# A change to a kernel

A Trainium2 kernel in raw Bass. Each change is traced through the code before it is run; then its result is given, and at the end why.

## The inputs

From the reference program:

~~~python
kernel_name = 'mk_adaln_d1_jaxref_r8_b235f4'
_drawn_inputs = setup_inputs
def setup_inputs(seed: int=0):
    np.random.seed(seed)
    _w = jnp.asarray
    def _L0_attn_setup():
        import jax, jax.numpy as jnp
        import numpy as np
        DIM = 128
        HEADS = 16
        DIM_HEAD = 64
        key = jax.random.key(seed)
        ks = jax.random.split(key, 6)
        inner = HEADS * DIM_HEAD
        s = lambda fan_in: 1.0 / np.sqrt(fan_in)
        return {'x': jax.random.normal(ks[0], (4, 512, DIM), dtype=jnp.float32), 'W_qkv': jax.random.normal(ks[1], (DIM, inner * 3), dtype=jnp.float32) * s(DIM), 'W_f': jax.random.normal(ks[2], (DIM_HEAD, DIM_HEAD), dtype=jnp.float32) * s(DIM_HEAD), 'b_f': jax.random.normal(ks[3], (DIM_HEAD,), dtype=jnp.float32) * 0.01, 'W_out': jax.random.normal(ks[4], (inner, DIM), dtype=jnp.float32) * s(inner), 'b_out': jax.random.normal(ks[5], (DIM,), dtype=jnp.float32) * 0.01}
    _L0_attn_in = _L0_attn_setup()
    def _L0_ffn_setup():
        import jax, jax.numpy as jnp
        import numpy as np
        D_MODEL = 128
        D_FFN = 256
        N_EXPERTS = 8
        TOP_K = 2
        B, S = (2, 256)
        LN_EPS = 1e-05
        key = jax.random.key(seed)
        ks = jax.random.split(key, 6)
        scale = 0.02
        x = jax.random.normal(ks[0], (B, S, D_MODEL), dtype=jnp.float32)
        w_router = jax.random.normal(ks[1], (N_EXPERTS, D_MODEL), dtype=jnp.float32) * scale
        w_gate = jax.random.normal(ks[2], (N_EXPERTS, D_FFN, D_MODEL), dtype=jnp.float32) * scale
        w_up = jax.random.normal(ks[3], (N_EXPERTS, D_FFN, D_MODEL), dtype=jnp.float32) * scale
        w_down = jax.random.normal(ks[4], (N_EXPERTS, D_MODEL, D_FFN), dtype=jnp.float32) * scale
        ln_gamma = jnp.ones((D_MODEL,), dtype=jnp.float32)
        ln_beta = jnp.zeros((D_MODEL,), dtype=jnp.float32)
        return {'x': x, 'w_router': w_router, 'w_gate': w_gate, 'w_up': w_up, 'w_down': w_down, 'ln_gamma': ln_gamma, 'ln_beta': ln_beta}
    _L0_ffn_in = _L0_ffn_setup()
    _L0_c = _w((lambda *s: np.random.randn(*s).astype(np.float32) * 0.05)(4, 128))
    _L0_wmod = _w((lambda *s: np.random.randn(*s).astype(np.float32) * 0.05)(128, 6 * 128) * 128 ** (-0.5))
    _d = {'L0_attn_x': _L0_attn_in['x'], 'L0_attn_W_qkv': _L0_attn_in['W_qkv'], 'L0_attn_W_f': _L0_attn_in['W_f'], 'L0_attn_b_f': _L0_attn_in['b_f'], 'L0_attn_W_out': _L0_attn_in['W_out'], 'L0_attn_b_out': _L0_attn_in['b_out'], 'L0_ffn_w_router': _L0_ffn_in['w_router'], 'L0_ffn_w_gate': _L0_ffn_in['w_gate'], 'L0_ffn_w_up': _L0_ffn_in['w_up'], 'L0_ffn_w_down': _L0_ffn_in['w_down'], 'L0_ffn_ln_gamma': _L0_ffn_in['ln_gamma'], 'L0_ffn_ln_beta': _L0_ffn_in['ln_beta'], 'L0_c': _L0_c, 'L0_wmod': _L0_wmod}
    _x0 = _d['L0_attn_x']
    _d['L0_attn_x'] = jax.random.normal(jax.random.fold_in(jax.random.key(seed), 1), (4, 1024, 128), dtype=_x0.dtype)
    del _x0
    return _d
def setup_inputs(seed=0):
    import zlib
    import numpy as np
    out = dict(_drawn_inputs(seed))
    spreads = {'L0_ffn_ln_gamma': (1.0, 0.2), 'L0_ffn_ln_beta': (0.0, 0.324)}
    factors = {'L0_attn_W_f': 3.586, 'L0_attn_b_f': 8.0, 'L0_attn_b_out': 4.715}
    for name, (base, spread) in spreads.items():
        noise = np.random.default_rng([zlib.crc32(name.encode()), seed]).standard_normal(out[name].shape)
        drawn = base * np.exp(spread * noise) if base else spread * noise
        out[name] = jnp.asarray(drawn.astype(out[name].dtype))
    for name, factor in factors.items():
        out[name] = (out[name] * factor).astype(out[name].dtype)
    return out
~~~

## The kernel

This version passes the check below. Parts that the changes do not touch are left out, as marked.

~~~python
from contextlib import ExitStack
import concourse.bass as bass
from concourse import mybir
ALU = mybir.AluOpType
ACT = mybir.ActivationFunctionType
F32 = mybir.dt.float32
F32R = mybir.dt.float32r
BF16 = mybir.dt.bfloat16
U32 = mybir.dt.uint32
AX_X = mybir.AxisListType.X
P = 128
def build_block(nc, x, wqkv, wf, bf, wout, bout, wrouter, wgate, wup, wdown, gamma, beta, cond, wmod, out):
    B, N, C = x.shape
    D = wf.shape[0]
    INNER = wout.shape[0]
    H = INNER // D
    E, F, _ = wgate.shape
    T = N // P
    G = T // 4
    NJ = INNER // P
    S = (2 * N + E * (P - 1)) // P
    NQ = (S + 3) // 4
    EPS = 1e-5
    BIG = 3.0e38
    assert C == P and D == 64 and H == 2 * NJ and F == 2 * P and T == 8 and E == 8 and G == 2
    ctx = ExitStack()
    with ctx:
# ... lines 28 to 31 left out
        ident = sb("ident", [P, P])
# ... lines 33 to 35 left out
        sel = sb("sel", [P, NJ, P], F32R)
        head_mask = sb("head_mask", [P, NJ, H])
        iota_e = sb("iota_e", [P, T, E])
        step128 = sb("step128", [P, E, T])
        before = sb("before", [P, E, E])
        iota_s = sb("iota_s", [P, S, E])
        neg_half = sb("neg_half", [P, T])
        nothing = sb("nothing", [P, 1])
        wqk_hi = sb("wqk_hi", [P, 2, INNER], F32R)
        wqk_lo = sb("wqk_lo", [P, 2, INNER], F32R)
        vo = sb("vo", [P, H, P])
# ... lines 47 to 57 left out
        q_act = sb("q_act", [P, G, NJ, 4 * P])
        flat = q_act[:, :, :, :].rearrange("p g j n -> p (g j n)")
# ... lines 60 to 62 left out
        hs = sb("hs", [P, S, P])
        y_sb = hs
# ... lines 65 to 81 left out
        ks_bd = sb("ks_bd", [P, NJ, H])
        m_sb = sb("m_sb", [P, NJ, P])
        norm_sb = sb("norm_sb", [H, 4 * P])
        recip_in = sb("recip_in", [P, 4, H])
        recip = sb("recip", [P, 4, 2 * 32])
        r_parts = sb("r_parts", [P, G, 4 * P], F32R)
        c_b = gt_sb[:, 0:B * P].rearrange("p (b c) -> p b c", c=P)
        qn = arena_a[:, 0:INNER].rearrange("p (a n) -> p a n", a=2)
        at_sb = arena_a[:, INNER:2 * INNER].rearrange("p (a n) -> p a n", a=2)
# ... lines 91 to 93 left out
        x2 = arena_t[:, INNER:2 * INNER].rearrange("p (t c) -> p t c", c=P)
# ... lines 95 to 117 left out
        passed = sb("passed", [P, S, E])
        owner = sb("owner", [P, S])
        owner_i = sb("owner_i", [P, 2, S], U32)
# ... lines 121 to 138 left out
        hs_end = flat[:, 4096:4096 + S * P].rearrange("p (s c) -> p s c", c=P)
        bank = [ctx.enter_context(nc.psum_tensor(f"bank{i}", [P, 512], F32)) for i in range(8)]
        rows_in = nc.dram_tensor("rows_in", [S * P, P], F32, kind="Internal").ap()
        rows_out = nc.dram_tensor("rows_out", [S * P, P], F32, kind="Internal").ap()
# ... lines 143 to 152 left out
        names = """x_in x_used var1 rstd1 var2 rstd2 var3 rstd3 h_ready w_ready ht_full ht_act ht_dve k_full k_biased k_relu
            g_done k_added q_full q_ready gt_copied ksum_full ks_ready m_full m_copied norm_full norm_copied normt_full
            r_ready rt_full r_hi r_lo rb_full qn_ready out_done at_copied att_full ga_ready x2_ready h2_ready h2t_full
            h2t_copied logit_full gap_ready tanh_done picks_ready rank_full owner_ready route_ready scattered ft_full
            ft_hi ft_lo gu_full silu_done hid_ready hidt_full hidt_copied y_full y_copied y_stored y1_weighed y_taken
            res_ready stored""".split()
        sm = {n: sem(n) for n in names}
# ... lines 160 to 165 left out
        def quad(q):
            return range(4 * q, min(4 * q + 4, S))
        block = ctx.enter_context(nc.Block())
        @block.sync
        def _(sp):
# ... lines 171 to 184 left out
            for row, src in ((bf_row, bf), (gamma_row, gamma), (beta_row, beta)):
                sp.dma_start(row[:, :], src.partition_broadcast(P)).then_inc(in_rows, 16)
            sp.dma_start(bout_col[:, :], bout.rearrange("(e a) -> e a", a=1)).then_inc(in_rows, 16)
            sp.wait_ge(zeroed, 3)
            sp.dma_start(rows_in.rearrange("(s p) c -> p s c", p=P), hs[:, :, :]).then_inc(sm["stored"], 16)
# ... lines 190 to 200 left out
            def store_rows(b):
                for q in range(NQ):
                    n = len(quad(q))
                    sp.wait_ge(sm["y_copied"], b * S + 4 * q + n)
# ... lines 205 to 214 left out
            def step(b, prev):
                sp.wait_ge(sm["x2_ready"], prev * G + G)
                load_x(b + 1)
                load_rows(prev, hs)
# ... lines 219 to 228 left out
            load_rows(B - 2, hs)
# ... lines 230 to 238 left out
        def _(pool):
# ... lines 240 to 248 left out
            pool.memset(hs[:, :, :], 0.0).then_inc(zeroed, 1)
            pool.memset(ident[:, :], 0.0)
# ... lines 251 to 260 left out
            select(ident[:, :], ALU.not_equal, 1.0, 0, [[-1, P]], 1)
            select(lower_bf[:, :], ALU.is_gt, 0.0, 0, [[1, P]], -1)
            sel_v = sel_f[:, :, :].rearrange("p j (s e) -> p j s e", s=2)
            for base in (0, -32):
                select(sel_v, ALU.not_equal, 1.0, base, [[-2, NJ], [-1, 2], [0, D]], 1)
            for s in range(2):
                select(head_mask[s * D:(s + 1) * D, :, :], ALU.not_equal, 1.0, -s, [[-2, NJ], [1, H]], 0)
# ... lines 268 to 272 left out
            link(pool.iota(iota_s[:, :, :], [[1, S], [0, E]], base=0, channel_multiplier=0,
                           allow_small_or_imprecise_dtypes=True))
            pool.memset(ones_col[:, :], 1.0).then_inc(const_ready, 1)
            pool.wait_ge(sm["stored"], 16)
            def rsqrt(k, b):
                _, _, var_e, rstd = norm_of[k]
                pool.wait_ge(sm[f"var{k}"], b + 1)
                pool.tensor_tensor(rstd[:, :], var_e[:, :], neg_half[:, :], ALU.pow).then_inc(sm[f"rstd{k}"], 1)
            def hold(name, value):
# ... lines 282 to 291 stand in the diff
                        pool.wait_ge(sm["k_added"], b * (T - 1) + t - 1)
                    pool.tensor_tensor(k_sum[:, :], kf[:, 0, :] if t == 1 else k_sum[:, :], kf[:, t % 2, :],
                                       ALU.add).then_inc(sm["k_added"], 1)
            def scatter(b, end=0):
                if not (isinstance(b, int) and b == 0):
                    pool.wait_ge(held, 2 * B - 3 if end else b * 2)
                hold("route_ready", b + 1)
                for t in range(T):
                    for k in range(2):
                        at = slots_i[:, end, k * T + t:k * T + t + 1]
                        pool.indirect_dma_start(out=rows_in, out_offset=bass.IndirectOffsetOnAxis(at, 0),
                                                in_=h2[:, t, :], in_offset=None).then_inc(sm["scattered"], 16)
            def gather(b, end=0):
                pool.wait_ge(held, 2 * B - 1 if end else (2 * B - 2 if isinstance(b, int) else b * 2 + 1))
                hold("y_stored", b * (16 * NQ) + 16 * NQ)
                for t in range(T):
                    for k, y_k in enumerate((y1, y2)):
                        at = slots_i[:, end, k * T + t:k * T + t + 1]
# ... lines 310 to 312 left out
            rsqrt(1, 0)
            sum_keys(0)
            rsqrt(1, 1)
            sum_keys(1, 0)
            scatter(0)
            with pool.Fori(1, B - 1) as b:
                rsqrt(1, b + 1)
                gather(b - 1)
                sum_keys(b + 1, b, b - 1)
                scatter(b)
            rsqrt(2, B - 1)
# ... lines 324 to 330 stand in the diff
        def _(act):
            act.dma_start(c_nat[:, :], cond).then_inc(in_cond, 16)
            act.dma_start(wmod_sb[:, :], wmod).then_inc(in_cond, 16)
            act.dma_start(wr_nat[:, :], wrouter).then_inc(in_cond, 16)
            job = [0]
            def evac(dst):
                act.wait_ge(su_full, job[0] + 1)
                src = bank[job[0] % 8][:, 0:512]
                act.activation(dst, src, ACT.Copy).then_inc(su_act, 1)
                job[0] += 1
            act.wait_ge(su_full, 1)
            act.activation(wr_t[:, :], bank[0][:, 0:E], ACT.Copy)
            act.activation(c_t[:, :], bank[0][:, 16:16 + B], ACT.Silu).then_inc(su_act, 1)
            act.wait_ge(su_act, 1)
            for b in range(B):
                act.activation(c_b[:, b, :], c_t[:, b:b + 1].to_broadcast([P, P]), ACT.Copy).then_inc(c_wide, 1)
            job[0] = 1
            act.wait_ge(su_full, 2)
            act.activation(ga_col[:, :, 0], bank[1][:, 0:B], ACT.Copy).then_inc(su_act, 1)
# ... lines 350 to 352 left out
            for k in range(2 * B):
                half = mod[:, (k // 2) * 768 + (k % 2) * 384:(k // 2) * 768 + (k % 2) * 384 + 384]
                act.wait_ge(su_full, job[0] + 1)
                act.activation(half, bank[job[0] % 8][:, 0:384], ACT.Copy).then_inc(su_act, 1)
# ... lines 357 to 365 left out
            def transposed(b):
                for g in range(G):
                    act.wait_ge(sm["ht_full"], b * G + g + 1)
                    act.activation(ht_hi[:, g * 512:g * 512 + 512], bank[g][:, :], ACT.Copy).then_inc(sm["ht_act"], 1)
            def keys(b, routed=None):
                for i in range(2 * T):
                    act.wait_ge(sm["k_biased"], b * 2 * T + i + 1)
                    half = kf[:, (i // 2) % 2, (i % 2) * 512:(i % 2) * 512 + 512]
                    act.activation(half, half, ACT.Relu).then_inc(sm["k_relu"], 1)
                    if routed is not None and i == 2 * 4 + 1:
                        tokens_copied(routed)
                    if routed is not None and i == 2 * 6 + 1:
                        gap_tanh(routed)
            def tokens_copied(b):
                for g in range(G):
                    act.wait_ge(sm["h2t_full"], b * G + g + 1)
                    act.activation(h2t[:, g * 512:g * 512 + 512], bank[6 + g][:, :], ACT.Copy
                                   ).then_inc(sm["h2t_copied"], 1)
            def gap_tanh(b):
                act.wait_ge(sm["gap_ready"], b + 1)
                act.activation(th[:, :], gap[:, :], ACT.Tanh, scale=0.5).then_inc(sm["tanh_done"], 1)
            def q_relu(b, g):
                for j in range(NJ):
                    i = NJ * g + j
                    act.wait_ge(sm["q_full"], b * G * NJ + i + 1)
                    act.activation(q_act[:, g, j, :], bank[Z[i % 3]][:, :], ACT.Relu, bias=bf_col[:, 0:1]
# ... lines 392 to 398 stand in the diff
            def queries(b, combined=None):
                act.wait_ge(sm["g_done"], b * T + T)
                if combined is not None:
                    act.wait_ge(sm["res_ready"], combined + 1)
                for k in range(2):
                    act.activation(gt_sb[:, k * 512:k * 512 + 512], bank[2 + k][:, :], ACT.Copy
                                   ).then_inc(sm["gt_copied"], 1)
                q_relu(b, 0)
                for k in range(4):
                    act.wait_ge(sm["m_full"], b * 4 + k + 1)
                    mb = bank[MB[k]][:, :].rearrange("p (a s d) -> p a s d", a=2, s=2)
                    act.activation(m_sb[0:D, 2 * k:2 * k + 2, :], mb[0:D, :, 0, :], ACT.Copy)
                    act.activation(m_sb[D:P, 2 * k:2 * k + 2, :], mb[D:P, :, 1, :], ACT.Copy
                                   ).then_inc(sm["m_copied"], 1)
# ... lines 413 to 420 stand in the diff
                    if q >= 2:
                        act.wait_ge(sm["gu_full"], b * S + 4 * q - 4)
                    act.activation(hst_hi[:, q % 2, 0:w], bank[FT][:, 0:w], ACT.Copy).then_inc(sm["ft_hi"], 1)
                fhi(0)
                for i in range(S + 1):
                    if i < S:
                        if i % 4 == 0 and i // 4 + 1 < NQ:
                            fhi(i // 4 + 1)
                        act.wait_ge(sm["gu_full"], b * S + i + 1)
                        if i >= 2:
                            act.wait_ge(sm["hid_ready"], b * S + i - 1)
                        act.activation(gate[:, i % 2, :], bank[i % 2][:, 0:F], ACT.Silu).then_inc(sm["silu_done"], 1)
                    if i >= 1:
                        act.wait_ge(sm["hidt_full"], b * S + i)
                        if i >= 3:
# ... lines 436 to 441 stand in the diff
                        gap_tanh(routed)
                    if combined is not None and i == 12:
                        for g in range(G):
                            weigh(combined, g)
            def weigh(b, g, end=0):
                act.wait_ge(sm["w_ready"], b + 1)
                act.wait_ge(gathered[g], b * (16 * T) + 16 * T)
                for t in range(4 * g, 4 * g + 4):
# ... lines 450 to 478 stand in the diff
            act.wait_ge(sm["res_ready"], B - 1)
            for g in range(G):
                weigh(B - 1, g, 1)
        @block.vector
        def _(dve):
            n = [0]
            def link(ins):
# ... lines 486 to 492 left out
            def statistics(k, src):
                stats, mv, var_e, _ = norm_of[k]
                for t in range(T):
                    ins = dve.bn_stats(stats[:, t, :], src[:, t, :])
# ... lines 497 to 501 left out
            def normalise(k, b, dst, src):
                _, mv, _, rstd = norm_of[k]
                dve.wait_ge(sm[f"rstd{k}"], b + 1)
                for t in range(T):
                    ins = dve.tensor_scalar(dst[:, t, :], src[:, t, :], mv[:, t, 0:1], rstd[:, t:t + 1],
# ... lines 507 to 509 left out
            dve.tensor_copy(sel[:, :, :], sel_f[:, :, :]).then_inc(sel_ready, 1)
# ... lines 511 to 542 left out
            dve.memset(r_parts[:, :, :].bitcast(F32), 0.0)
# ... lines 544 to 551 left out
            def h_rest(b):
                for g in range(G):
                    dve.wait_ge(sm["ht_act"], b * G + g + 1)
                    o = g * 512
                    dve.tensor_tensor(ht_lo[:, o:o + 512], bank[g][:, :], ht_hi[:, o:o + 512].bitcast(F32),
                                      ALU.subtract).then_inc(sm["ht_dve"], 1)
            def wide(ap, k=E):
                return ap.unsqueeze(2).to_broadcast([P, ap.shape[1], k])
            def picks(b):
                dve.wait_ge(sm["logit_full"], b + 1)
                link(dve.tensor_copy(logit[:, :, :], bank[5][:, 0:T * E].rearrange("p (t e) -> p t e", e=E)))
                for top, pick in ((top1, pick1), (top2, pick2)):
# ... lines 564 to 569 left out
                    if top is top1:
# ... lines 571 to 575 left out
            def route(b, end=0):
# ... lines 577 to 589 left out
                dve.tensor_copy(slots_i[:, end, :], slots[:, :]).then_inc(sm["route_ready"], 1)
                link(dve.tensor_tensor(tile1[:, :], tile0[:, :], n_tiles[:, :], ALU.add))
                link(dve.tensor_tensor(passed[:, :, :], tile1[:, :].unsqueeze(1).to_broadcast([P, S, E]),
                                       iota_s[:, :, :], ALU.is_le))
                link(dve.tensor_reduce(owner[:, :], passed[:, :, :], AX_X, ALU.add))
                dve.tensor_scalar(owner_i[:, end, :], owner[:, :], float(E - 1), None, ALU.min
                                  ).then_inc(sm["owner_ready"], 1)
                dve.wait_ge(sm["tanh_done"], b + 1)
                dve.tensor_scalar(w2[:, end, :], th[:, :], 0.5, 0.5, ALU.mult, ALU.add)
                dve.tensor_scalar(w1[:, end, :], th[:, :], -0.5, 0.5, ALU.mult, ALU.add).then_inc(sm["w_ready"], 1)
            def norm2(b, part, src=x2):
                if part == 0:
                    dve.wait_ge(sm["x2_ready"], b * G + G)
                    statistics(2, src)
                else:
                    link(normalise(2, b, h2, src))
                    link(dve.tensor_tensor(h2[:, :, :], h2[:, :, :], modrow(b, 4), ALU.mult))
                    dve.tensor_tensor(h2[:, :, :], h2[:, :, :], modrow(b, 3), ALU.add).then_inc(sm["h2_ready"], 1)
            def keys(b, routed=None, combined=None):
# ... lines 609 to 614 stand in the diff
                        dve.wait_ge(sm["k_added"], b * (T - 1) + max(1, t - 2))
                    dst = kf[:, t % 2, (i % 2) * 512:(i % 2) * 512 + 512]
                    dve.tensor_tensor(dst.rearrange("p (h d) -> p h d", d=D),
                                      bank[Z[i % 3]][:, :].rearrange("p (h d) -> p h d", d=D), bias, ALU.add
                                      ).then_inc(sm["k_biased"], 1)
                    if i % 2 and routed is not None:
                        if t == 0:
                            norm2(routed, 0)
                        elif t == 1:
                            norm2(routed, 1)
                        elif t == 5:
                            picks(routed)
# ... lines 627 to 633 stand in the diff
                        elif t == 6:
                            finish(combined)
            def queries(b):
                link(dve.tensor_copy(ga_now[:, :], ga_col[:, :, :].rearrange("p b k -> p (b k)")[:, bass.ds(b * 2, 2)]))
                dve.wait_ge(sm["ksum_full"], b + 1)
                dve.tensor_tensor(ks_bd[:, :, :], head_mask[:, :, :],
                                  bank[5][:, 0:NJ].unsqueeze(2).to_broadcast([P, NJ, H]), ALU.mult
                                  ).then_inc(sm["ks_ready"], 1)
            def recips(b, g):
                dve.wait_ge(sm["normt_full"], b * G + g + 1)
                link(dve.tensor_scalar(recip_in[:, :, :],
                                       bank[6 + g][:, 0:4 * H].rearrange("p (t h) -> p t h", h=H),
                                       1e-6, None, ALU.add))
                link(dve.reciprocal(recip[:, :, 0:H], recip_in[:, :, :]))
                dve.tensor_copy(recip[:, :, 32:32 + H], recip[:, :, 0:H]).then_inc(sm["r_ready"], 1)
            def recips_rest(b, g):
# ... lines 650 to 656 stand in the diff
                    dve.tensor_tensor(hst_lo[:, q % 2, 0:w], bank[FT][:, 0:w],
                                      hst_hi[:, q % 2, 0:w].bitcast(F32), ALU.subtract).then_inc(sm["ft_lo"], 1)
                flo(0)
                for i in range(S + 2):
                    if i < S:
                        if i % 4 == 0 and i // 4 + 1 < NQ:
                            flo(i // 4 + 1)
                        dve.wait_ge(sm["silu_done"], b * S + i + 1)
                        if i >= 2:
                            dve.wait_ge(sm["hidt_full"], b * S + i - 1)
                        dve.tensor_tensor(hid[:, i % 2, :], bank[i % 2][:, F:2 * F], gate[:, i % 2, :], ALU.mult
                                          ).then_inc(sm["hid_ready"], 1)
                    if i >= 2:
                        dve.wait_ge(sm["y_full"], b * S + i - 1)
# ... lines 671 to 677 stand in the diff
                            norm2(routed, 0, x2_end)
                        elif i == 2:
                            norm2(routed, 1, x2_end)
                        elif i == 10:
                            picks(routed)
                        elif i == 14:
                            route(routed, 1)
                    if combined is not None:
                        if i == 12:
                            weigh(combined)
                            statistics(3, y)
                        elif i == 14:
                            normalise_y(combined)
                            finish(combined)
            def onto_x2(b, src):
                dve.wait_ge(sm["stored"], b * 16 + 16)
                dve.tensor_tensor(res[:, :, :], src[:, :, :], modrow(b, 5), ALU.add)
            def weigh(b, end=0, halves=range(G)):
                dve.wait_ge(sm["w_ready"], b + 1)
                for g in halves:
                    dve.wait_ge(sm["y1_weighed"], b * G + g + 1)
                    dve.wait_ge(gathered[g], b * (16 * T) + 16 * T)
# ... lines 700 to 724 stand in the diff
                    dve.tensor_tensor(dst[:, 4 * g:4 * g + 4, :],
                                      bank[6 + g][:, :].rearrange("p (t c) -> p t c", c=P),
                                      x_sb[:, 4 * g:4 * g + 4, :], ALU.add).then_inc(sm["x2_ready"], 1)
            h_rest(0)
            keys(0)
# ... lines 730 to 738 stand in the diff
            with dve.Fori(1, B - 1) as b:
                dve.sem_clear(dve_chain)
# ... lines 741 to 750 stand in the diff
            dve.sem_clear(dve_chain)
            n[0] = 0
# ... lines 753 to 758 stand in the diff
            weigh(B - 1, 1)
            statistics(3, y)
            normalise_y(B - 1)
            finish(B - 1)
        @block.tensor
        def _(pe):
            job = [0]
# ... lines 766 to 777 left out
            pe.transpose(bk[:, 0:E], wr_nat[:, :], ident[0:E, 0:E])
            pe.transpose(bk[:, 16:16 + B], c_nat[:, :], ident[0:B, 0:B]).then_inc(su_full, 1)
# ... lines 780 to 783 left out
            for k in range(6):
                bk = take()
                for i in range(4):
                    o = (4 * k + i) * P
                    ins = pe.transpose(bk[:, i * P:(i + 1) * P], wqkv_nat[:, o:o + P], ident[:, :])
# ... lines 789 to 811 left out
            for e in range(E):
                splits.append(job[0])
                bk = take()
                for i in range(4):
                    src = (wg_nat, wu_nat)[i // 2][:, 2 * e + i % 2, :]
                    ins = pe.transpose(bk[:, i * P:(i + 1) * P], src, ident[:, :])
                ins.then_inc(su_full, 1)
            pe.wait_ge(in_down, 16)
            for k in range(4):
                bk = take()
                for i in range(4):
                    e, f = 2 * k + i // 2, i % 2
                    ins = pe.transpose(bk[:, i * P:(i + 1) * P], wd_nat[:, e, f * P:(f + 1) * P], ident[:, :])
# ... lines 825 to 832 left out
            def transposes(b, ready, src, full, banks):
                pe.wait_ge(sm[ready], b + 1)
                for g in range(G):
                    for i in range(4):
                        ins = pe.transpose(bank[banks[g]][:, i * P:(i + 1) * P], src[:, 4 * g + i, :], ident[:, :])
                    ins.then_inc(sm[full], 1)
            def keys(b, routed=None):
                for t in range(T + 1):
# ... lines 841 to 848 left out
                    if routed is not None and t == 4:
                        transposes(routed, "h2_ready", h2, "h2t_full", (6, 7))
                    if routed is not None and t == 5:
                        logits(routed)
                    if routed is not None and t == 7:
# ... lines 854 to 876 left out
                ins.then_inc(sm["rank_full"], 1)
            def q_features(b, g):
                for j in range(NJ):
                    i = NJ * g + j
                    if i >= 3:
                        pe.wait_ge(sm["q_ready"], b * G * NJ + i - 2)
                    f, tok = slice(j * P, (j + 1) * P), slice(g * 512, g * 512 + 512)
# ... lines 884 to 894 stand in the diff
                pe.wait_ge(sm["norm_copied"], b * G + g + 1)
                for i in range(4):
                    ins = pe.matmul(bank[6 + g][:, H * i:H * i + H], norm_sb[:, i * P:(i + 1) * P],
                                    ident[0:H, 0:H], start=True, stop=True)
                ins.then_inc(sm["normt_full"], 1)
            def recips_t(b, g):
                pe.wait_ge(sm["r_ready"], b * G + g + 1)
                pe.transpose(bank[6 + g][0:32, 0:P], recip[:, 0, 0:32], ident[:, :])
                for i in range(4):
                    ins = pe.transpose(bank[6 + g][0:64, i * P:(i + 1) * P], recip[:, i, :], ident[:, :])
                ins.then_inc(sm["rt_full"], 1)
            def queries(b, routed=None):
                q_features(b, 0)
                if routed is not None:
                    pe.wait_ge(sm["route_ready"], routed + 1)
                pe.wait_ge(sm["k_added"], b * (T - 1) + T - 1)
                for j in range(NJ):
# ... lines 912 to 915 left out
                for k in range(4):
                    for i in range(2):
                        j = 2 * k + i
                        ins = pe.matmul(bank[MB[k]][:, i * 256:(i + 1) * 256], gt_sb[:, j * P:(j + 1) * P],
                                        vo[:, 2 * j:2 * j + 2, :], start=True, stop=True)
                    ins.then_inc(sm["m_full"], 1)
                q_features(b, 1)
# ... lines 923 to 946 stand in the diff
                        pe.wait_ge(sm["ft_lo"], b * NQ + q)
# ... lines 948 to 962 stand in the diff
                        tok = slice((i % 4) * P, (i % 4 + 1) * P)
# ... lines 964 to 969 stand in the diff
                        if k >= 1:
                            pe.wait_ge(sm["hidt_copied"], b * S + k)
                        for f in range(2):
                            ins = pe.transpose(bank[HT][:, f * P:(f + 1) * P],
                                               hid[:, k % 2, f * P:(f + 1) * P], ident[:, :])
                        ins.then_inc(sm["hidt_full"], 1)
                    if i >= 2:
                        k = i - 2
                        pe.wait_ge(sm["hidt_copied"], b * S + k + 1)
                        if k >= 1:
                            pe.wait_ge(sm["y_copied"], b * S + k)
                        for f in range(2):
# ... lines 982 to 987 stand in the diff
                        elif i == 9:
                            logits(routed)
# ... lines 990 to 1005 stand in the diff
            pe.wait_ge(sm["ht_dve"], G)
# ... lines 1007 to 1028 stand in the diff
        'L0_ffn_w_router', 'L0_ffn_w_gate', 'L0_ffn_w_up', 'L0_ffn_w_down', 'L0_ffn_ln_gamma', 'L0_ffn_ln_beta',
        'L0_c', 'L0_wmod']
def kernel(**inputs):
    import numpy as np
    import concourse.bacc as bacc
    from concourse import mybir as mb
    from concourse.bass_utils import run_bass_kernel_spmd
    nc = bacc.Bacc("TRN2", target_bir_lowering=False, num_devices=1)
# ... lines 1037 to 1046 left out
~~~

## The check

Each version is built for the chip and then run in the instruction-level simulator with its race detector on. The run must end, and the outputs must be finite and agree with the reference within bounds. A version can fail by a data race, a semaphore race, a deadlock, NaN or inf, wrong values, a read of memory that it has not written, or a refusal by the build. The simulator fills memory that was never written with NaN and refuses most reads of bytes that still belong to an earlier tile. The race detector takes semaphore waits and drains, with what follows from them, as order. Queue order serves between TensorE's matmuls and transposes, except in the row-tile case below; on another engine it does not order a compute instruction's write after an earlier compute instruction's read, whatever the distance. It also counts as data races, when nothing orders them, two engines on one PSUM bank and 32-partition quadrant, reads included; two matmuls from different row tiles of one tiling mode into one bank and quadrant; and two Pool instructions in which different Q7 cores both read or both write the same 16 partitions, the cores being counted from each operand's start partition. A wait on an engine's compute instruction covers its earlier compute instructions. Most reads of SBUF or PSUM bytes last written under another tensor's name are refused, padding included.

## Change 1, to the kernel above

~~~diff
--- before.py
+++ after.py
@@ -282,10 +282,10 @@
                 pool.wait_ge(sm[name], value)
                 pool.tensor_tensor(nothing[:, :], nothing[:, :], nothing[:, :], ALU.add).then_inc(held, 1)
             def sum_keys(b, routed=None, combined=None):
+                if routed is not None:
+                    rsqrt(2, routed)
                 for t in range(1, T):
-                    if t == 2 and routed is not None:
-                        rsqrt(2, routed)
-                    if t == 5 and combined is not None:
+                    if t == 4 and combined is not None:
                         rsqrt(3, combined)
                     pool.wait_ge(sm["k_relu"], b * 2 * T + 2 * t + 2)
                     if t >= 2:
@@ -324,7 +324,7 @@
             scatter(B - 1, 1)
             gather(B - 2)
             rsqrt(3, B - 2)
-            pool.wait_ge(sm["y_taken"], B - 1)
+            pool.wait_ge(sm["y_taken"], (B - 1) * G)
             gather(B - 1, 1)
             rsqrt(3, B - 1)
         @block.scalar
@@ -392,7 +392,9 @@
                                    ).then_inc(sm["q_ready"], 1)
             def norms(b, g):
                 act.wait_ge(sm["norm_full"], b * G + g + 1)
-                act.activation(norm_sb[:, :], bank[5][0:H, :], ACT.Copy).then_inc(sm["norm_copied"], 1)
+                if g:
+                    act.wait_ge(sm["normt_full"], b * G + g)
+                act.activation(norm_sb[:, :], bank[5 - g][0:H, :], ACT.Copy).then_inc(sm["norm_copied"], 1)
             def recips(b, g):
                 act.wait_ge(sm["rt_full"], b * G + g + 1)
                 act.activation(r_parts[0:64, g, :], bank[6 + g][0:64, :], ACT.Copy).then_inc(sm["r_hi"], 1)
@@ -413,8 +415,7 @@
                 q_relu(b, 1)
                 norms(b, 0)
                 norms(b, 1)
-                recips(b, 0)
-            def experts(b, routed=None, combined=None):
+            def experts(b, during=None, routed=None, combined=None):
                 def fhi(q):
                     w = len(quad(q)) * P
                     act.wait_ge(sm["ft_full"], b * NQ + q + 1)
@@ -436,6 +437,8 @@
                             act.wait_ge(sm["y_full"], b * S + i - 2)
                         act.activation(hid_t[:, (i - 1) % 2, :], bank[HT][:, 0:F], ACT.Copy
                                        ).then_inc(sm["hidt_copied"], 1)
+                    if during is not None and i in (1, 4):
+                        recips(during, i // 4)
                     if routed is not None and i == 8:
                         tokens_copied(routed)
                     if routed is not None and i == 15:
@@ -450,29 +453,31 @@
                     ins = act.activation(y[:, t, :], y1[:, t, :], ACT.Copy, scale=w1[:, end, t:t + 1])
                 ins.then_inc(sm["y1_weighed"], 1)
             def attended(b, scattered=None, gathered_b=None):
-                recips(b, 1)
                 if scattered is not None:
                     act.wait_ge(sm["scattered"], scattered * (32 * T) + 32 * T)
                 for g in range(G):
                     act.wait_ge(sm["out_done"], b * G * NJ + NJ * (g + 1))
                     act.activation(at_sb[:, g, :], bank[4 + g][:, :], ACT.Identity, scale=ga_now[:, 0:1],
                                    bias=ga_now[:, 1:2]).then_inc(sm["at_copied"], 1)
-                    if gathered_b is not None and g == 0:
-                        for half in range(G):
-                            weigh(gathered_b, half)
+                    if gathered_b is not None:
+                        weigh(gathered_b, g)
             transposed(0)
             keys(0)
             queries(0)
             transposed(1)
+            recips(0, 0)
+            recips(0, 1)
             attended(0)
             keys(1, 0)
             queries(1)
             with act.Fori(1, B - 1) as b:
                 transposed(b + 1)
-                experts(b - 1)
+                experts(b - 1, during=b)
                 attended(b, b - 1, b - 1)
                 keys(b + 1, b)
                 queries(b + 1, b - 1)
+            recips(B - 1, 0)
+            recips(B - 1, 1)
             attended(B - 1, scattered=B - 2)
             experts(B - 2, routed=B - 1)
             experts(B - 1, combined=B - 2)
@@ -609,6 +614,8 @@
                 bias = bf_row[:, :].unsqueeze(1).to_broadcast([P, 512 // D, D])
                 for i in range(2 * T):
                     t = i // 2
+                    if combined is not None and i == 1:
+                        weigh(combined, halves=(1,))
                     dve.wait_ge(sm["k_full"], b * 2 * T + i + 1)
                     if i % 2 == 0 and t >= 2:
                         dve.wait_ge(sm["g_done"], b * T + t - 1)
@@ -627,7 +634,7 @@
                         elif t == T - 1:
                             route(routed)
                     if i % 2 and combined is not None:
-                        if t == 3:
+                        if t == 2:
                             statistics(3, y)
                         elif t == 4:
                             normalise_y(combined)
@@ -650,7 +657,7 @@
                 dve.wait_ge(sm["r_hi"], b * G + g + 1)
                 dve.tensor_tensor(r_parts[32:64, g, :], bank[6 + g][32:64, :], r_parts[32:64, g, :].bitcast(F32),
                                   ALU.subtract).then_inc(sm["r_lo"], 1)
-            def experts(b, src=x2, end=0, routed=None, combined=None):
+            def experts(b, src=x2, end=0, during=None, routed=None, combined=None):
                 def flo(q):
                     w = len(quad(q)) * P
                     dve.wait_ge(sm["ft_hi"], b * NQ + q + 1)
@@ -671,7 +678,14 @@
                         if end and i == 2:
                             dve.wait_ge(sm["y_stored"], b * (16 * NQ))
                         dve.tensor_copy(y_sb[:, i - 2, :], bank[YB][:, 0:P]).then_inc(sm["y_copied"], 1)
-                    if i == (20 if end else 4):
+                    if during is not None:
+                        if i == 1:
+                            recips_rest(during, 0)
+                        elif i == 2:
+                            recips(during, 1)
+                        elif i == 4:
+                            recips_rest(during, 1)
+                    if i == (20 if end else 6):
                         onto_x2(b, src)
                     if routed is not None:
                         if i == 0:
@@ -700,25 +714,24 @@
                     for t in range(4 * g, 4 * g + 4):
                         ins = dve.scalar_tensor_tensor(y[:, t, :], y2[:, t, :], w2[:, end, t:t + 1], y[:, t, :],
                                                        ALU.mult, ALU.add)
-                ins.then_inc(sm["y_taken"], 1)
-                dve.wait_ge(sm["y_taken"], b + 1)
+                    ins.then_inc(sm["y_taken"], 1)
+                    dve.wait_ge(sm["y_taken"], b * G + g + 1)
             def normalise_y(b):
                 link(normalise(3, b, y, y))
                 link(dve.tensor_tensor(y[:, :, :], y[:, :, :], modrow(b, 2), ALU.mult))
             def finish(b):
                 dve.tensor_tensor(res[:, :, :], y[:, :, :], res[:, :, :], ALU.add).then_inc(sm["res_ready"], 1)
             def attended(b, dst=x2, combined=None, end=False):
-                recips_rest(b, 1)
                 for g in range(G):
                     for j in range(NJ):
                         i = NJ * g + j
+                        if combined is not None and i == 13:
+                            weigh(combined, halves=(0,))
                         dve.wait_ge(sm["rb_full"], b * G * NJ + i + 1)
                         if i >= 2:
                             dve.wait_ge(sm["out_done"], b * G * NJ + i - 1)
                         dve.tensor_tensor(qn[:, i % 2, :], bank[2 + i % 2][:, :], q_act[:, g, j, :], ALU.mult
                                           ).then_inc(sm["qn_ready"], 1)
-                if combined is not None:
-                    weigh(combined)
                 dve.wait_ge(sm["x_in"], 32 * B if end else b * 32 + 48)
                 for g in range(G):
                     dve.wait_ge(sm["att_full"], b * G + g + 1)
@@ -730,9 +743,10 @@
             queries(0)
             norm1(1)
             recips(0, 0)
+            h_rest(1)
             recips_rest(0, 0)
-            h_rest(1)
             recips(0, 1)
+            recips_rest(0, 1)
             attended(0)
             keys(1, routed=0)
             queries(1)
@@ -741,10 +755,8 @@
                 n[0] = 0
                 norm1(b + 1)
                 recips(b, 0)
-                recips_rest(b, 0)
                 h_rest(b + 1)
-                recips(b, 1)
-                experts(b - 1)
+                experts(b - 1, during=b)
                 attended(b, combined=b - 1)
                 keys(b + 1, routed=b, combined=b - 1)
                 queries(b + 1)
@@ -753,6 +765,7 @@
             recips(B - 1, 0)
             recips_rest(B - 1, 0)
             recips(B - 1, 1)
+            recips_rest(B - 1, 1)
             attended(B - 1, dst=x2_end, end=True)
             experts(B - 2, routed=B - 1)
             experts(B - 1, src=x2_end, end=1, combined=B - 2)
@@ -884,11 +897,9 @@
                     product(bank[Z[i % 3]][:, :], wqk_hi[:, 0, f], wqk_lo[:, 0, f], ht_hi[:, tok], ht_lo[:, tok]
                             ).then_inc(sm["q_full"], 1)
             def norms(b, g):
-                if g:
-                    pe.wait_ge(sm["norm_copied"], b * G + g)
                 for j in range(NJ):
                     pe.wait_ge(sm["q_ready"], b * G * NJ + NJ * g + j + 1)
-                    ins = pe.matmul(bank[5][0:H, :], ks_bd[:, j, :], q_act[:, g, j, :], start=j == 0,
+                    ins = pe.matmul(bank[5 - g][0:H, :], ks_bd[:, j, :], q_act[:, g, j, :], start=j == 0,
                                     stop=j == NJ - 1)
                 ins.then_inc(sm["norm_full"], 1)
             def norms_t(b, g):
@@ -923,24 +934,31 @@
                 pe.wait_ge(sm["ks_ready"], b + 1)
                 pe.wait_ge(sm["m_copied"], b * 4 + 4)
                 norms(b, 0)
+                norms(b, 1)
                 norms_t(b, 0)
-                norms(b, 1)
-                recips_t(b, 0)
-            def attend(b, g, between=None):
-                pe.wait_ge(sm["r_lo"], b * G + g + 1)
-                for j in range(NJ + 1):
-                    if j < NJ:
-                        i = NJ * g + j
+            def attend(b):
+                for i in range(G * NJ + 1):
+                    if i < G * NJ:
+                        if i % NJ == 0:
+                            pe.wait_ge(sm["r_lo"], b * G + i // NJ + 1)
                         if i >= 2:
                             pe.wait_ge(sm["qn_ready"], b * G * NJ + i - 1)
-                        pe.matmul(bank[2 + i % 2][:, :], sel[:, j, :], r_parts[:, g, :], start=True, stop=True
-                                  ).then_inc(sm["rb_full"], 1)
-                    if j >= 1:
-                        i = NJ * g + j - 1
-                        pe.wait_ge(sm["qn_ready"], b * G * NJ + i + 1)
-                        pe.matmul(bank[4 + g][:, :], m_sb[:, j - 1, :], qn[:, i % 2, :], start=j == 1,
-                                  stop=j == NJ).then_inc(sm["out_done"], 1)
-            def experts(b, src=hs, end=0, routed=None):
+                        pe.matmul(bank[2 + i % 2][:, :], sel[:, i % NJ, :], r_parts[:, i // NJ, :], start=True,
+                                  stop=True).then_inc(sm["rb_full"], 1)
+                    if i >= 1:
+                        g, j = divmod(i - 1, NJ)
+                        pe.wait_ge(sm["qn_ready"], b * G * NJ + i)
+                        pe.matmul(bank[4 + g][:, :], m_sb[:, j, :], qn[:, (i - 1) % 2, :], start=j == 0,
+                                  stop=j == NJ - 1).then_inc(sm["out_done"], 1)
+                for g in range(G):
+                    pe.wait_ge(sm["at_copied"], b * G + g + 1)
+                    for i in range(4):
+                        ins = pe.transpose(bank[6 + g][:, i * P:(i + 1) * P], at_sb[:, g, i * P:(i + 1) * P],
+                                           ident[:, :])
+                    ins.then_inc(sm["att_full"], 1)
+            def experts(b, src=hs, end=0, during=None, routed=None):
+                def owner_of(i):
+                    return pe.value_load(owner_i[0:1, end, i:i + 1], min_val=0, max_val=E - 1)
                 def tokens_t(q):
                     pe.wait_ge(hs_in[q], b * 16 + 16)
                     if q >= 1:
@@ -948,15 +966,16 @@
                     for i, s in enumerate(quad(q)):
                         ins = pe.transpose(bank[FT][:, i * P:(i + 1) * P], src[:, s, :], ident[:, :])
                     ins.then_inc(sm["ft_full"], 1)
+                pe.wait_ge(sm["owner_ready"], b + 1)
                 tokens_t(0)
-                pe.wait_ge(sm["owner_ready"], b + 1)
-                expert = {}
+                expert = {0: owner_of(0)}
+                if during is not None:
+                    pe.wait_ge(sm["ht_dve"], during * G + 2 * G)
                 for i in range(S + 2):
                     if i < S:
                         if i % 4 == 0 and i // 4 + 1 < NQ:
                             pe.wait_ge(sm["ft_lo"], b * NQ + i // 4 + 1)
                             tokens_t(i // 4 + 1)
-                        expert[i] = pe.value_load(owner_i[0:1, end, i:i + 1], min_val=0, max_val=E - 1)
                         pe.wait_ge(sm["ft_lo"], b * NQ + i // 4 + 1)
                         if i >= 2:
                             pe.wait_ge(sm["hid_ready"], b * S + i - 1)
@@ -964,6 +983,8 @@
                         cols = bass.ds(expert[i] * (2 * F), 2 * F)
                         product(bank[i % 2][:, :], hst_hi[:, (i // 4) % 2, tok], hst_lo[:, (i // 4) % 2, tok],
                                 wgu_hi[:, cols], wgu_lo[:, cols]).then_inc(sm["gu_full"], 1)
+                        if i + 1 < S:
+                            expert[i + 1] = owner_of(i + 1)
                     if 1 <= i <= S:
                         k = i - 1
                         pe.wait_ge(sm["hid_ready"], b * S + k + 1)
@@ -982,6 +1003,13 @@
                             ins = pe.matmul(bank[YB][:, 0:P], hid_t[:, k % 2, f * P:(f + 1) * P],
                                             wd[:, bass.ds(expert[k] * (2 * P) + f * P, P)], start=f == 0, stop=f == 1)
                         ins.then_inc(sm["y_full"], 1)
+                    if during is not None:
+                        if i == 1:
+                            recips_t(during, 0)
+                        elif i == 2:
+                            norms_t(during, 1)
+                        elif i == 4:
+                            recips_t(during, 1)
                     if routed is not None:
                         if i == 7:
                             transposes(routed, "h2_ready", h2, "h2t_full", (6, 7))
@@ -990,16 +1018,10 @@
                         elif i == 13:
                             ranks(routed)
                 pe.wait_ge(sm["y_copied"], b * S + S)
-            def attended(b):
+            def reciprocals(b):
+                recips_t(b, 0)
+                norms_t(b, 1)
                 recips_t(b, 1)
-                attend(b, 0)
-                attend(b, 1)
-                for g in range(G):
-                    pe.wait_ge(sm["at_copied"], b * G + g + 1)
-                    for i in range(4):
-                        ins = pe.transpose(bank[6 + g][:, i * P:(i + 1) * P], at_sb[:, g, i * P:(i + 1) * P],
-                                           ident[:, :])
-                    ins.then_inc(sm["att_full"], 1)
             def next_tokens(b):
                 transposes(b, "h_ready", h_sb, "ht_full", (0, 1))
             next_tokens(0)
@@ -1007,22 +1029,19 @@
             keys(0)
             queries(0)
             next_tokens(1)
-            norms_t(0, 1)
-            attended(0)
+            reciprocals(0)
+            attend(0)
             pe.wait_ge(sm["ht_dve"], 2 * G)
             keys(1, 0)
             queries(1, 0)
             with pe.Fori(1, B - 1) as b:
                 next_tokens(b + 1)
-                norms_t(b, 1)
-                pe.wait_ge(sm["ht_dve"], b * G + 2 * G)
-                pe.wait_ge(sm["r_ready"], b * G + G)
-                experts(b - 1)
-                attended(b)
+                experts(b - 1, during=b)
+                attend(b)
                 keys(b + 1, b)
                 queries(b + 1, b)
-            norms_t(B - 1, 1)
-            attended(B - 1)
+            reciprocals(B - 1)
+            attend(B - 1)
             experts(B - 2, routed=B - 1)
             experts(B - 1, src=hs_end, end=1)
 _INS = ['L0_attn_x', 'L0_attn_W_qkv', 'L0_attn_W_f', 'L0_attn_b_f', 'L0_attn_W_out', 'L0_attn_b_out',
~~~

### Trace

1. Hunks in order.
 - Pool `sum_keys`: `rsqrt(2)` moves to the start and `rsqrt(3)` to t=4.
 - Pool tail: the `y_taken` target becomes (B-1)*G = 6.
 - ACT `norms`: waits `normt_full` for g=1 and reads bank 5-g.
 - ACT `queries`: loses `recips(b,0)`.
 - ACT `experts`: gains `during`, with recips at i=1 and i=4.
 - ACT `attended`: loses `recips` and weighs half g after each `at_copied`.
 - ACT main: explicit recips calls.
 - DVE `keys`: weighs half 1 at i=1, `statistics(3)` at t=2.
 - DVE `experts`: `during` work, `onto_x2` at i=6.
 - DVE `weigh`: two `y_taken` increments per batch.
 - DVE `attended`: half 0 at i=13.
 - DVE main: `recips_rest` calls moved.
 - PE `norms`: drops its `norm_copied` wait and writes bank 5-g.
 - PE `queries`: order becomes norms 0, norms 1, norms_t 0.
 - PE `attend`: one loop over 16.
 - PE `experts`: owner loads one ahead, `ht_dve` wait after `tokens_t(0)`, `during` work at i=1, 2, 4.
 - PE main: follows these.

2. `rsqrt(2, routed)` at the start of Pool `sum_keys` waits `var2` ≥ routed+1. DVE supplies it in `norm2(routed,0)` at t=0 of `keys`, after k_full 1 and 2. The Pool-fed wait `k_added` in DVE `keys` comes later than t=0, so no cycle forms. `rsqrt(3)` at t=4 needs `statistics(3,y)`, issued after DVE's i=5, while `k_added` of earlier t is already supplied. DVE `normalise_y` is at t=4, and its `rstd3` depends on Pool passing t=3. Pool passes t=3 on `k_relu` 8, fed by `k_biased` 8, which precedes DVE's t=4 tail. This closes.

3. `y_taken`: weigh(b) brings it to b*G+g+1, that is 1 and 2 for b=0, and 6 after weigh(2) with B=4. Pool's 6 matches weigh(B-2) complete. Lines 310 to 312 of `gather` are left out. `y` for batch b-1 is written by ACT only after `queries` waited `res_ready` for the preceding combined batch.

4. Half 0 on DVE at i=13 waits `y1_weighed` b*G+1. ACT supplies it after `out_done` 8 of the current batch, which needs qn 8 and both halves' `r_lo`, raised by DVE before `attended`. DVE has issued 13 qn by then, so no cycle. Half 1 comes after `out_done` 16, and DVE takes it in the following `keys`. No cycle there either.

5. `norm_sb` has one copy. Does the second ACT norms overwrite it while PE reads it? `act.wait_ge(sm["normt_full"], b * G + g)` with g=1 waits for PE's first norms_t, now issued after PE `norms(b,1)`. PE `norms_t(b,0)` needs only `norm_copied` b*G+1, given by ACT `norms(b,0)`. This is ordered and acyclic.

6. PE `norms(b,1)` now writes `bank[5 - g][0:H, :]`, bank 4, partitions 0-15. Who else uses bank 4 just before? The definition of `Z` is left out, but printed lines narrow it. During `keys`, three Z banks rotate. Meanwhile banks 2 and 3 hold the result that `queries` copies through `bank[2 + k]`. Bank 5 takes the logits that `picks` reads. Banks 6 and 7 take the h2 transposes at t=4, whose printed wait is only `h2_ready`. That leaves 0, 1 and 4. The reuse wait `q_ready ≥ ... i - 2` for product i means reader i-3 is done, which requires three distinct banks. So Z holds 0, 1 and 4 in some order.

7. Hand run of `queries(0)`. In `q_features(0,1)`, product i=15 waits `q_ready` ≥ 13, so relus i=0..12 are finished. Relus 13, 14 and 15 may still be pending, one on each Z bank, so one of them reads bank 4 whatever the order of Z. Next on PE: `ks_ready` ≥ 1 comes from DVE after `ksum_full` and says nothing about these relus. `m_copied` ≥ 4 comes from ACT before `q_relu(b,1)`. `norms(0,0)` waits `q_ready` 1..8, already true. `norms(0,1)` with j=0 waits `q_ready` ≥ 0+8+0+1 = 9, already true, and issues with `start=True` into bank 4.

8. Is there another edge from relus 13..15 to that matmul? In the old code `pe.wait_ge(sm["norm_copied"], b * G + g)` gave it, because ACT `norms(b,0)` follows all of `q_relu(b,1)`. `norms_t(b,0)` carried the same wait and came before `norms(b,1)`. The change deletes the first and moves the second after. Waits for `q_ready` 14..16 occur only at j=5..7, after j=0..4 have written bank 4. Thus ACT's `act.activation(q_act[:, g, j, :], bank[Z[i % 3]][:, :], ACT.Relu, ...)` on bank 4, all partitions, is unordered with the PE write on quadrant 0. The Trainium skill's PSUM page says any TensorE write beside a ScalarE read of one bank and quadrant collides; queue order on PE alone does not involve ACT. The write also targets the data the relu has yet to read, so no column split rescues it.

9. Could timing save it? `norms(0,0)` puts eight matmuls in between, so the actual relus may finish first. The detector counts waits, not elapsed time, so the pair is still reported.

10. Remaining places. In the loop, PE issues `tokens_t(0)` before the `ht_dve` wait and no longer has `norms_t(b,1)` ahead of it. If FT were bank 4, ACT's norms read would be exposed too; FT is not printed, so this stays open. `attend` keeps the two-slot `qn` and rb waits: at i=8 it waits `qn_ready` 7 before reusing bank 2, and `r_lo` is awaited at 0 and 8. `owner_of(0)` follows `owner_ready`. In `during`, ACT `recips(during,0)` at i=1 waits `rt_full`, PE's i=1 tail, whose inputs come from DVE `recips(b,0)` issued before experts; no cycle is seen.

11. Weighing: the missing order on bank 4 exists on every schedule and arises in the very first `queries(0)`, before any loop or experts code. The forecast is a data race, a PSUM conflict between PE `norms(b,1)` and ACT `q_relu(b,1)`. The remaining doubt is the unprinted `Z`, which elimination fixes.

Verdict before the run: it fails with a data race (chance of passing: 10 in 100).

### Result

The version failed with a data race.

~~~text
PsumBankConflict: PSUM bank conflict (core 0): PE WRITE(bank4) and the earlier Activation READ(bank4) both use PSUM bank 4, partitions 0-31, and nothing orders them: the earlier instruction is Activation instruction #87 and engine PE is only synchronized with Activation instructions through #85.
Prior Instruction I-841 : ACT Activation wait:S[q_full]>=15 out=[dt.float32@q_act_set+7168:[[8192, 128], [1, 512]]] in=[dt.float32@bank4_set:[[512, 128], [1, 512]], dt.float32@bf_col_set:[[1, 128], [1, 1]], 1, 0] func=ActivationFunctionType.Relu  update:S[q_ready]++1
Current Instruction I-3609 :  PE Matmult wait:S[q_ready]>=9 out=[dt.float32@bank4_set:[[512, 16], [1, 512]]] in=[dt.float32@q_act_set+4096:[[8192, 128], [1, 512]], dt.float32@ks_bd_set:[[128, 128], [1, 16]]] start_tensor_calc=True stop_tensor_calc=False tile_size=(128, 32) tile_position=(0, 0) 
~~~

## Trying a fix

Steps 7 and 8 found it: Activation #87, the relu with `q_full` >= 15, reads bank 4, while the matmul waiting `q_ready` >= 9 knows Activation only through #85. Before `norms(b, 1)` writes, PE must await all sixteen relus; the new order and second bank can stay.

~~~diff
--- before.py
+++ after.py
@@ -898,4 +898,6 @@
                             ).then_inc(sm["q_full"], 1)
             def norms(b, g):
+                if g:
+                    pe.wait_ge(sm["q_ready"], b * G * NJ + G * NJ)
                 for j in range(NJ):
                     pe.wait_ge(sm["q_ready"], b * G * NJ + NJ * g + j + 1)
~~~

The new wait covers every relu of the batch, so the bank 4 write follows its reader. ACT supplies the count from `q_full` alone, before its norms, so no cycle forms. One risk remains: `tokens_t(0)` now precedes every wait that covers ACT `norms(b, 1)`, which would race if the unprinted `FT` were bank 4. Banks 2 and 3 would be safe, and one of them seems more likely. Unprinted arena sharing is a smaller doubt. Chance of passing: 72 in 100.

The patched version passed the check.

The run confirms that the new wait cures the fault, and shows no second one; nothing was run on a chip. "PE must await all sixteen relus" is too strong: bank 4's reader, i=14, is covered at 15. The relu i=15 reads another bank, and only the last matmul of `norms(b, 1)`, j=7, needs its result. "From `q_full` alone" is false: ACT first waits `m_full`, harmlessly, as PE signals it earlier. `FT` was a guess at left-out lines; the pass does not name its bank.

## Why change 1 failed

The Trainium skill's PSUM page gives the rule: engines are kept apart per bank and quadrant, and an overlap raises `PSUM_COLLISION` and spoils reads. Before the change, separation came from bank 5 and from ACT's copy, which follows `q_relu(b, 1)`. Nothing on a chip orders the failing pair either, so rows 0-15 could be lost before the relu reads them; whether timing overlaps them is not run.

The trace in hindsight. The forecast was right, by the real cause, and steps 7 and 8 decided it.

Step 6 found the `Z` banks by elimination, since their definition is left out; the message settles that `Z[2]` is bank 4, while the places of 0 and 1 stay unprinted. Step 10 left open whether `FT` is bank 4; no result names `FT`, though the patched version passes with `tokens_t(0)` where the change put it. The waits checked in steps 2 to 5 are borne out only by the patched version passing. The trace named no second fault, and none showed.

To carry over. When a group of matmuls moves to another PSUM bank, or a wait ahead of it is removed or moved, list the last reads and writes by other engines of that bank in the quadrants the group writes, and check that the waits ahead of the first matmul cover them all, not merely the producer of the operand it reads.
